# A change to a kernel

A Trainium2 kernel in raw Bass. Each change is traced through the code before it is run; then its result is given, and at the end why.

## The inputs

From the reference program:

~~~python
kernel_name = 'mk_adaln_ffn_d2_seqx_r8_19e266'
~~~

The reference program's inputs, by name, type and shape:

~~~text
x: float32 [16, 128, 128]
fside_BxSxS_0: float32 [16, 128, 128]
itok_B_18_1004: int32 [16]
itok_B_0_2: int32 [16]
L0_cond_Wq: float32 [128, 128]
L0_cond_bq: float32 [128]
L0_cond_Wk: float32 [128, 128]
L0_cond_bk: float32 [128]
L0_cond_Wv: float32 [128, 128]
L0_cond_bv: float32 [128]
L0_cond_Wo: float32 [128, 128]
L0_cond_bo: float32 [128]
L0_cond_b_prev: float32 [1, 1, 128]
L0_cond_b_self: float32 [1, 1, 128]
L0_ffn_gate_w: float32 [128, 24]
L0_ffn_gate_b: float32 [24]
L0_ffn_w1: float32 [24, 128, 512]
L0_ffn_b1: float32 [24, 512]
L0_ffn_w2: float32 [24, 512, 128]
L0_ffn_b2: float32 [24, 128]
L1_cond_W1: float32 [128, 32]
L1_cond_b1: float32 [32]
L1_cond_v: float32 [32]
L1_ffn_gate_w: float32 [8, 128]
L1_ffn_w_gate: float32 [8, 128, 176]
L1_ffn_w_up: float32 [8, 128, 176]
L1_ffn_w_down: float32 [8, 176, 128]
L1_ffn_sw_gate: float32 [128, 352]
L1_ffn_sw_up: float32 [128, 352]
L1_ffn_sw_down: float32 [352, 128]
~~~

## The kernel

This version passes the check below. Parts that the changes do not touch are left out, as marked.

~~~python
from contextlib import ExitStack
import concourse.bass as bass
from concourse import mybir
ALU = mybir.AluOpType
ACT = mybir.ActivationFunctionType
AX_X = mybir.AxisListType.X
F32 = mybir.dt.float32
BF16 = mybir.dt.bfloat16
I32 = mybir.dt.int32
U32 = mybir.dt.uint32
P = 128
B = 16
H = 16
DH = P // H
NG, NJ = 4, 4
SCALE = float(DH) ** -0.5
BIG = 1.0e30
E0, F0 = 24, 512
C0 = F0 // P
RUNS = B + 1
REGION = RUNS * P
RING = 4
PAD_TILES = RING - 1
ZERO_TILES = 12
MIN_TILES = B * P * 2 // P
MAX_TILES = B * P * 2 // P + E0 + PAD_TILES + 1
YROWS = MAX_TILES * P
E1, F1 = 8, 176
FS = 2 * F1
FR = F1 - P
NSH = [(0, 128), (128, 128), (256, 96)]
NS1 = len(NSH)
RW = P + 2
TILES1 = B * P * 2 // P + E1
RING1 = 10
FILL_TILES = 14
FILLS = 10
XS_TILES = FILLS * FILL_TILES
YS1 = B * P * 2
A1 = 32
ROUTE_SCALE = 2.5
BLK = 4
NB = B // BLK
W = BLK * P
def attention_moe_kernel(nc, a, out, at_dram, ids_dram, ys_dram, xs1_dram, ys1_dram):
    ctx = ExitStack()
    with ctx:
        def sb(name, shape, dt=F32):
            return ctx.enter_context(nc.sbuf_tensor(name, shape, dt))
        def bank(name):
            return ctx.enter_context(nc.psum_tensor(name, [P, 512], F32))
        def sem(name):
            return ctx.enter_context(nc.semaphore(name))
# ... lines 54 to 56 left out
        before = sb("before", [P, P], BF16)
# ... lines 58 to 91 left out
        woT, boR = rest_w[:, 0:P], rest_w[:, P:2 * P]
        gate0 = rest_w[:, 2 * P:2 * P + E0]
        biasB = rest_w[:, 2 * P + E0:3 * P + 2 * E0]
        bv_col, b1_col = (rest_w[:, 3 * P + 2 * E0 + n:3 * P + 2 * E0 + n + 1] for n in range(2))
        cbias = sb("cbias", [P, 3])
        second_w = sb("second_w", [P, A1 + E1 + 2 * FS + P])
        w1c = second_w[:, 0:A1]
        gate1T = second_w[:, A1:A1 + E1]
        wsg, wsu = (second_w[:, A1 + E1 + n * FS:A1 + E1 + (n + 1) * FS] for n in range(2))
        vB = second_w[0:A1, A1 + E1 + 2 * FS:]
        wgu1 = sb("wgu1", [P, E1, 2 * F1])
        wda1 = sb("wda1", [P, E1, P])
        wdb1 = sb("wdb1", [FR, E1, P])
        wsd = sb("wsd", [P, len(NSH), P])
        xfT = [sb(f"xfT{i}", [P, 2 * P]) for i in range(2)]
        kA = sb("kA", [P, P])
        qb, prod = (sb(n, [P, P]) for n in ("qb", "prod"))
        valid = poolbias
        cself, cdiff = sb("cself", [P, 1]), sb("cdiff", [P, 1])
        qexp = [sb(f"qexp{i}", [P, H, P]) for i in range(2)]
        v_third = sb("v_third", [P, NJ, P])
        v_room = [qexp[0][:, NJ:2 * NJ, :], qexp[1][:, NJ:2 * NJ, :], v_third[:, :, :]]
        v32 = [t.rearrange("p j (a c) -> p (j a) c", c=32) for t in v_room]
        v_flat = [t.rearrange("p j c -> p (j c)") for t in v_room]
        oT = qexp[0][:, 2 * NJ:2 * NJ + 2, :].rearrange("p g q -> p (g q)")
        kexp = [t[:, 3 * NJ:4 * NJ, :] for t in qexp]
        rowmask = sb("rowmask", [P, NG])
        mx = sb("mx", [P, H])
        ntop = sb("ntop", [P, H])
        sm = sb("sm", [P, H])
        nself = [sb(f"nself{i}", [P, H]) for i in range(2)]
# ... lines 123 to 229 left out
        pool_const = sem("pool_const")
        dve_const = sem("dve_const")
        cb_in_ps = sem("cb_in_ps")
        cb_ready = sem("cb_ready")
        wog_ready = sem("wog_ready")
        s_in = [sem(f"s_in{i}") for i in range(2)]
        t_in_ps = sem("t_in_ps")
        a_in_ps = sem("a_in_ps")
        qb_ready = sem("qb_ready")
        t1_ready = sem("t1_ready")
        mid_in_ps = sem("mid_in_ps")
        mid_read = sem("mid_read")
        z_in_ps = sem("z_in_ps")
        kqv_in_ps = sem("kqv_in_ps")
        kT_ready = sem("kT_ready")
        kA_ready = sem("kA_ready")
        rows_masked = sem("rows_masked")
        prod_ready = sem("prod_ready")
        qexp_pool = sem("qexp_pool")
        v_ready = sem("v_ready")
        shift_ready = sem("shift_ready")
        ws_ready = sem("ws_ready")
        top_ready = sem("top_ready")
        oT_ready = sem("oT_ready")
        v_zeroed = sem("v_zeroed")
        kexp_ready = sem("kexp_ready")
        exp_done = sem("exp_done")
        pT_in_ps = sem("pT_in_ps")
        pT_ready = sem("pT_ready")
        pv_done = sem("pv_done")
        att_ready = sem("att_ready")
        att_in_ps = sem("att_in_ps")
# ... lines 262 to 335 left out
        VW = DH + 1
        ps_ks, ps_k = psY[:, 0:P], psY[:, P:2 * P]
        ps_self = psY[:, 2 * P:2 * P + H]
        ps_rank, ps_tot = (psY[:, 2 * P + H + E0 * k:2 * P + H + E0 * (k + 1)] for k in range(2))
# ... lines 340 to 346 left out
        def place(g, t):
            return 2 * NG * (g // 2) + 2 * t + g % 2
        FIRST_CONSTS = 8
        CONSTS = 17
        ALL_CONSTS = CONSTS + 20
        CHAIN_TYPES = 13
        STEPS = B + 6
        FRONT_PE, FRONT_ACT, BACK_PE, BACK_ACT, BACK_DVE = 3, 3, 5, 4, 5
        LOADS = 6
        def active(i, lag):
            return 0 <= i - lag < B
        def atleast(eng, s, v):
            if v > 0:
                eng.wait_ge(s, v)
        def carry(eng):
            eng.sem_inc(carried, 1)
        block = ctx.enter_context(nc.Block())
        @block.sync
        def _(sp):
            def load(i):
                atleast(sp, mid_in_ps, i - 1)
                sp.dma_start(xfT[i % 2][:, :], a["xfT"][i]).then_inc(s_in[i % 2], 16)
# ... lines 369 to 385 left out
            def store(b):
                sp.wait_ge(a_ready, b + 1)
                sp.dma_start(at_dram[b], a_all[:, b, :]).then_inc(a_stored, 16)
            def keep_w2(e):
                for k in range(e, e + 2):
                    sp.dma_start(w2_all[:, k, :], a["L0_ffn_w2"][k]).then_inc(w2_in, 16)
            for i in range(4, LOADS):
                keep_w2(2 * (i - 4))
            sp.dma_start(b2_all, a["L0_ffn_b2"].unsqueeze(0).broadcast_to([P, E0, P])).then_inc(biases_in, 16)
            sp.wait_ge(pool_const, ALL_CONSTS)
            xs1_t = xs1_dram.rearrange("(g m p) d -> g p m d", p=P, m=FILL_TILES)
            for i in range(LOADS, B):
                load(i)
                store(i - LOADS)
                keep_w2(2 * (i - 4))
                sp.dma_start(xs1_t[i - LOADS], fill[:, :].unsqueeze(1).broadcast_to([P, FILL_TILES, RW])).then_inc(filled, 16)
            ys_t = ys_dram.rearrange("(j p) d -> p j d", p=P)
            for b in range(B - LOADS, B):
                for j in range((b - B + LOADS) * ZERO_TILES, MAX_TILES, 3 * ZERO_TILES) if b < B - LOADS + 3 else ():
                    sp.dma_start(ys_t[:, j:j + ZERO_TILES, :], zrow[:, :].unsqueeze(1).broadcast_to([P, ZERO_TILES, P])).then_inc(zeroed, 16)
                store(b)
            sp.wait_ge(plan_ready, 1)
            nl = sp.value_load(rounds[0:1, 0:1], min_val=MIN_TILES // RING - 1, max_val=MAX_TILES // RING - 1)
            w1_d = a["L0_ffn_w1"]
            def load_tile(j, r, wait):
                if wait is not None:
                    sp.wait_ge(gelu_done, C0 * wait)
                e = sp.value_load(table_i[0:1, bass.ds(j, 1)], min_val=0, max_val=E0 - 1)
                sp.dma_start(w1[r][:, :], w1_d[bass.ds(e, 1)].rearrange("o d f -> (o d) f")).then_inc(tile_in[r], 16)
            ys_t = ys_dram.rearrange("(j p) d -> j p d", p=P)
            BEHIND = RING
            def send(j, r):
                sp.wait_ge(y_ready, j + 1)
                sp.dma_start(ys_t[bass.ds(j, 1)].rearrange("o p d -> (o p) d"), yb[r][:, :]).then_inc(y_out[r], 16)
            def loads_and_sends(n):
                for r in ring:
                    load_tile(RING * n + r, r, RING * n + (r - RING + 1))
                    if not isinstance(n, int) or RING * n + r >= BEHIND:
                        send(RING * n + (r - BEHIND), (r - BEHIND) % RING)
# ... lines 425 to 457 left out
        def _(pool):
            g = nc.gpsimd
            def select(t, op, pattern, base, mult, fill):
                return g.affine_select(out=t, in_=t, compare_op=op, fill=fill, base=base, pattern=pattern,
                                       channel_multiplier=mult)
            steps = [0]
            def done(ins):
                steps[0] += 1
                ins.then_inc(pool_const, 1)
                pool.wait_ge(pool_const, steps[0])
            done(g.memset(ident[:, :], 0.0))
            done(select(ident[:, :], ALU.not_equal, [[-1, P]], 0, 1, 1.0))
# ... lines 470 to 494 left out
                if i == 1:
                    for k in range(2):
                        done(g.iota(rows[k][:, :, P:P + 1].bitcast(U32), pattern=[[2 * P, B], [0, 1]], base=k, channel_multiplier=2))
                    done(g.memset(fill[:, :], 0.0))
                    done(g.iota(fill[:, P:P + 1].bitcast(U32), pattern=[[0, 1]], base=YS1, channel_multiplier=1))
                    for t in range(8):
                        done(g.memset(pow8[0:1, t:t + 1], float(8 ** t)))
                    done(g.iota(region1[:, :], pattern=[[REGION, E1]], base=0, channel_multiplier=0, allow_small_or_imprecise_dtypes=True))
                    done(g.iota(held1[:, :], pattern=[[REGION, E1]], base=0, channel_multiplier=0, allow_small_or_imprecise_dtypes=True))
                    assert steps[0] == ALL_CONSTS
            def expand(b):
                if b == 0:
                    pool.wait_ge(rows_masked, 1)
                    pool.wait_ge(chain_c, 7)
                atleast(pool, a_in_ps, 4 * (b - 1))
                pool.wait_ge(kA_ready, b + 1)
                g.tensor_tensor(kexp[b % 2], kA[:, :].unsqueeze(1).broadcast_to([P, NG, P]),
                                rowmask[:, :].unsqueeze(2).broadcast_to([P, NG, P]), ALU.mult).then_inc(kexp_ready, 1)
                pool.wait_ge(qb_ready, b + 1)
                g.tensor_tensor(qexp[b % 2][:, 0:NJ, :], qb[:, :].unsqueeze(1).broadcast_to([P, NJ, P]),
                                headmask[:, :].unsqueeze(2).broadcast_to([P, NJ, P]), ALU.mult).then_inc(qexp_pool, 1)
            def send_tokens(b):
                pool.wait_ge(slots_ready, b + 1)
                g.tensor_copy(slots[:, b, :], slotf[:, b, :]).then_inc(slots_cast, 1)
                pool.wait_ge(slots_cast, b + 1)
                if b == 0:
                    pool.wait_ge(listed, 16 * (RUNS * E0 // (P // 2) + 1))
                for k in range(2):
                    g.indirect_dma_start(ids_dram.rearrange("r (t o) -> (r t) o", o=1), bass.IndirectOffsetOnAxis(ap=slots[:, b, k:k + 1], axis=0),
                                         tok[:, b:b + 1], None).then_inc(scattered, 16)
            for i in range(1, STEPS + 1):
                if active(i, 7):
                    send_tokens(i - 7)
                if active(i, 1):
                    expand(i - 1)
                second_layer_constants(i - 1)
            pool.wait_ge(plan_ready, 1)
            pool.wait_ge(scattered, 32 * B)
            g.indirect_dma_start(tile_ids[:, :], None, ids_dram,
                                 bass.IndirectOffsetOnAxis(ap=tile_list[:, 0:1], axis=0)).then_inc(rows_in, 16)
            def gather_tile(j, r, wait):
                if wait is not None:
                    pool.wait_ge(xT_in_ps, wait)
                g.tensor_copy(row_r[r][:, :], tile_rows[:, bass.ds(j, 1)]).then_inc(copied, 1)
                pool.wait_ge(copied, j + 1)
                carry(pool)
                g.indirect_dma_start(xt[r][:, :], None, at_dram.rearrange("b t d -> (b t) d"),
                                     bass.IndirectOffsetOnAxis(ap=row_r[r][:, 0:1], axis=0)).then_inc(xt_in[r], 16)
            pool.wait_ge(rows_ready, 1)
            pool.wait_ge(a_stored, 16 * B)
            for r in ring:
                gather_tile(r, r, None)
            nl = pool.value_load(rounds[0:1, 0:1], min_val=MIN_TILES // RING - 1, max_val=MAX_TILES // RING - 1)
            with pool.Fori(1, nl + 1) as n:
                for r in ring:
                    gather_tile(RING * n + r, r, RING * n + (r - RING + 1))
            gather_tile(RING * nl + RING, 0, RING * nl + 1)
            for r in ring:
                pool.wait_ge(y_out[r], 16)
            pool.wait_ge(yslot_ready, 1)
            for r in ring:
                pool.wait_ge(y_out[r], nl * 16 + 16)
            carry(pool)
            def collect(k):
                if k >= 2:
                    pool.wait_ge(x2_ready, k - 1)
                for t in range(BLK):
                    for s, y in ((0, y1), (1, y2)):
                        n = 2 * (BLK * k + t) + s
                        g.indirect_dma_start(y[k % 2][:, t, :], None, ys_dram,
                                             bass.IndirectOffsetOnAxis(ap=yslot[:, n:n + 1], axis=0)).then_inc(gathered[k % 2], 16)
            def send_rows(k):
                pool.wait_ge(b_act, BACK_ACT * k + 3)
                pool.wait_ge(b_dve, BACK_DVE * k + 5)
                for t in range(BLK):
                    b = BLK * k + t
                    for s in range(2):
                        g.indirect_dma_start(xs1_dram, bass.IndirectOffsetOnAxis(ap=places1[:, b, s:s + 1], axis=0),
                                             rows[s][:, b, :], None).then_inc(rows_sent, 16)
# ... lines 574 to 579 left out
            for j in range(TILES1):
                r = j % RING1
                pool.wait_ge(yb1_ready, j + 1)
                pool.wait_ge(xt1_in[r], 16 * (j // RING1 + 1))
                g.indirect_dma_start(ys1_dram, bass.IndirectOffsetOnAxis(ap=xt1[r][:, P:P + 1].bitcast(U32), axis=0),
                                     yb1[r][:, :], None, bounds_check=YS1 - 1, oob_is_err=False).then_inc(y1_sent[r], 16)
        @block.tensor
        def _(pe):
# ... lines 588 to 592 left out
            def scores(b, g):
                if not 0 <= b < B:
                    return
                if g == 0:
                    pe.wait_ge(qexp_pool, b + 1)
                    pe.wait_ge(kexp_ready, b + 1)
                atleast(pe, exp_done, 4 * b + (g - 1))
                pe.matmul(psA[g % 2][:, :], qexp[b % 2][:, g, :], kexp[b % 2].rearrange("p g k -> p (g k)"), start=True, stop=True).then_inc(a_in_ps, 1)
            def turned_weights(b, g):
                if not 0 <= b < B:
                    return
                pe.wait_ge(exp_done, 4 * b + (g + 1))
                atleast(pe, pT_ready, 4 * b + (g - 1))
                for j in range(NJ):
                    m = pe.transpose(psT[g % 2][:, j * P:(j + 1) * P], ps[g % 2][:, j, :], ident[:, :])
                m.then_inc(pT_in_ps, 1)
# ... lines 609 to 705 left out
            def transpose_tile(j, r, n):
                pe.wait_ge(xt_in[r], 16 * (n + 1))
                pe.transpose(banks[4 + r % 2][:, 0:P], xt[r][:, :], ident[:, :]).then_inc(xT_in_ps, 1)
            def up(j, r, n, first):
                pe.wait_ge(tile_in[r], 16 * (n + 1))
                pe.wait_ge(xT_ready, j + 1)
                for c in range(C0):
                    if not first or r > 0:
                        pe.wait_ge(gelu_done, C0 * (j - 1) + (c + 1))
                    pe.matmul(banks[c][:, 0:P], w1[r][:, c * P:(c + 1) * P], xT[r % 2][:, :], start=True, stop=True).then_inc(hid_in_ps, 1)
            def down(j, r):
                e = pe.value_load(table_i[0:1, bass.ds(j, 1)], min_val=0, max_val=E0 - 1)
                for c in range(C0):
                    pe.wait_ge(gelu_done, C0 * j + (c + 1))
                    m = pe.matmul(banks[6 + r % 2][:, 0:P], hT[r % 2][:, c, :],
                                  w2_all[:, bass.ds(e, 1), c * P:(c + 1) * P].rearrange("p o d -> p (o d)"), start=(c == 0), stop=(c == C0 - 1))
                m.then_inc(t_in_ps, 1)
            def round_of_tiles(n, first):
                for r in ring:
                    j = RING * n + r
                    up(j, r, n, first)
                    transpose_tile(j + 1, (r + 1) % RING, n + (r + 1) // RING)
                    if r > 0 or not first:
                        if not first or r >= 3:
                            pe.wait_ge(y_ready, j - 2)
                        down(j - 1, (r - 1) % RING)
# ... lines 732 to 791 left out
            def shared(k, c):
                n = NS1 * k + c
                f, m = NSH[c]
                up, down = (banks[2], banks[3]) if c != 1 else (pc[k % 2], pd[k % 2])
                if c == 1:
                    if k + 2 < NB:
                        pe.wait_ge(f_dve, k + 3)
                elif n > 0:
                    pe.wait_ge(hsh_ready, n - 1 if c == 2 else n)
                pe.matmul(up[0:m, :], wsg[:, f:f + m], plT[k % 2], start=True, stop=True)
                pe.matmul(down[0:m, :], wsu[:, f:f + m], plT[k % 2], start=True, stop=True).then_inc(gu_in_ps, 1)
            def shared_down(k):
                acc = pr[k % 2]
                pe.wait_ge(hsh_ready, NS1 * (k + 1))
                pe.wait_ge(b_act, BACK_ACT * k + 3)
                for t in range(BLK):
                    for c, (f, m) in enumerate(NSH):
                        y = pe.matmul(acc[:, t * P:(t + 1) * P], hsh[c][0:m, t * P:(t + 1) * P], wsd[0:m, c, :], start=(c == 0), stop=(c == NS1 - 1))
                y.then_inc(out_acc, 1)
# ... lines 811 to 823 left out
            def expert(j):
                if words[j // 8] is None:
                    words[j // 8] = pe.value_load(words1[0:1, j // 8:j // 8 + 1], min_val=0, max_val=8 ** 8 - 1)
                return (words[j // 8] // 8 ** (j % 8)) % 8
            def turn_tile1(j):
                r = j % RING1
                pe.wait_ge(xt1_in[r], 16 * (j // RING1 + 1))
                if j >= 2:
                    pe.wait_ge(xT1_ready, j - 1)
                pe.transpose(banks[j % 2][:, 0:P], xt1[r][:, 0:P], ident[:, :]).then_inc(xT1_in_ps, 1)
            def up1(j):
                e = expert(j)
                pe.wait_ge(xT1_ready, j + 1)
                if j >= 2:
                    pe.wait_ge(ht1_ready, j - 1)
                pe.matmul(banks[2 + j % 2][:, 0:2 * F1], xT1[j % 2][:, :], wgu1[:, bass.ds(e, 1), :].rearrange("p o f -> p (o f)"),
                          start=True, stop=True).then_inc(gu1_in_ps, 1)
            def turn_hidden1(j):
                pe.wait_ge(ht1_ready, j + 1)
                if j >= 2:
                    pe.wait_ge(hT1_ready, j - 1)
                for c in range(2):
                    m = pe.transpose(banks[4 + j % 2][:, c * P:(c + 1) * P], ht1[j % 2][:, c * P:(c + 1) * P], ident[:, :])
                m.then_inc(hT1_in_ps, 1)
            def down1(j):
                e = expert(j)
                pe.wait_ge(hT1_ready, j + 1)
                if j >= 2:
                    pe.wait_ge(yb1_ready, j - 1)
                y = banks[6 + j % 2][:, 0:P]
                pe.matmul(y, hT1[j % 2][:, 0:P], wda1[:, bass.ds(e, 1), :].rearrange("p o d -> p (o d)"), start=True, stop=False)
                pe.matmul(y, hT1[j % 2][0:FR, P:2 * P], wdb1[:, bass.ds(e, 1), :].rearrange("p o d -> p (o d)"), start=False, stop=True).then_inc(y1_in_ps, 1)
# ... lines 856 to 868 left out
        def _(act):
            s = nc.scalar
            def weights(b, g):
                if not 0 <= b < B:
                    return
                act.wait_ge(top_ready, 4 * b + (g + 1))
                atleast(act, pT_in_ps, 4 * b + (g - 1))
                for t in range(NG):
                    h = place(g, t)
                    m = s.activation(ps[g % 2][:, t, :], psA[g % 2][:, t * P:(t + 1) * P], ACT.Exp, bias=ntop[:, h:h + 1])
                m.then_inc(exp_done, 1)
            def keep_turned(b, g):
                if not 0 <= b < B:
                    return
                act.wait_ge(pT_in_ps, 4 * b + (g + 1))
                atleast(act, pv_done, 4 * b + (g - 1))
                s.activation(pT[g % 2][:, :], psT[g % 2][:, :], ACT.Identity).then_inc(pT_ready, 1)
            for i in range(1, STEPS):
                weights(i - 3, 3)
                if active(i, 3):
                    act.wait_ge(shift_ready, i - 2)
                    atleast(act, att_ready, i - 4)
                    s.activation(ws[(i - 3) % 2][:, :], sm[:, :], ACT.Exp).then_inc(ws_ready, 1)
                keep_turned(i - 3, 2)
                weights(i - 2, 0)
                if active(i, 1):
                    if i == 1:
                        act.wait_ge(v_zeroed, 3)
                        act.wait_ge(chain_c, 4)
                    act.wait_ge(z_in_ps, i)
                    atleast(act, pv_done, 4 * (i - 3))
                    s.activation(v32[(i - 1) % 3][:, :, 0:VW], ps_v1, ACT.Identity, scale=keymask[:, i - 1:i]).then_inc(v_ready, 1)
                keep_turned(i - 3, 3)
                weights(i - 2, 1)
                if active(i, 1):
                    if i == 1:
                        act.wait_ge(cb_ready, 1)
                    act.wait_ge(q_in_ps, i)
                    atleast(act, qexp_pool, i - 1)
                    atleast(act, prod_ready, i - 1)
                    s.activation(qb[:, :], ps_q, ACT.Identity, bias=cbias[:, 2:3]).then_inc(qb_ready, 1)
                keep_turned(i - 2, 0)
                weights(i - 2, 2)
                if active(i, 3):
                    act.wait_ge(pv_done, 4 * (i - 2))
                    atleast(act, mid_in_ps, i - 1)
                    s.activation(oT, psO[:, 0:2 * P], ACT.Identity).then_inc(oT_ready, 1)
                if active(i, 4):
                    if i == 4:
                        act.wait_ge(w_rest, 16 * 2)
                    act.wait_ge(att_in_ps, i - 3)
                    atleast(act, kqv_in_ps, i - 1)
                    s.activation(attT[i % 2][:, :], ps_att, ACT.Identity, bias=bv_col).then_inc(attT_ready, 1)
                keep_turned(i - 2, 1)
            act.wait_ge(chain_l, 5 * B)
            s.activation(eg[:, :], gap[:, :], ACT.Exp).then_inc(gap_exp, 1)
            act.wait_ge(gap_exp, 1)
            s.activation(gelu_warm[:, :], eg[:, 0:1], ACT.Gelu)
            act.wait_ge(plan_ready, 1)
            nl = act.value_load(rounds[0:1, 0:1], min_val=MIN_TILES // RING - 1, max_val=MAX_TILES // RING - 1)
            def round_of_tiles(n, first):
                for r in ring:
                    j = RING * n + r
                    for c in range(C0):
                        act.wait_ge(hid_in_ps, C0 * j + (c + 1))
                        if c == 0:
                            if not first or r >= 2:
                                act.wait_ge(t_in_ps, RING * n + (r - 1))
                        s.activation(hT[r % 2][:, c, :], banks[c][:, 0:P], ACT.Gelu,
                                     bias=w1[r][:, F0 + c:F0 + c + 1]).then_inc(gelu_done, 1)
# ... lines 939 to 942 left out
            def front(k, stage):
                if stage == 0:
                    act.wait_ge(f_pe, FRONT_PE * k + 1)
                    s.activation(x2T, pc[k % 2][:, :], ACT.Identity).then_inc(f_act, 1)
                if stage == 1:
                    act.wait_ge(f_pe, FRONT_PE * k + 2)
                    s.activation(th[:, :], pd[k % 2][0:A1, :], ACT.Tanh, bias=b1_col[0:A1]).then_inc(f_act, 1)
                if stage == 2:
                    act.wait_ge(f_dve, k + 1)
                    for t in range(BLK):
                        m = s.activation(pe_[:, t, :], ms[:, t, :], ACT.Exp, bias=nm[:, t:t + 1], accum_out=psum_[:, t:t + 1])
                    m.then_inc(f_act, 1)
# ... lines 955 to 968 left out
            def shared(k, c):
                n, m = NS1 * k + c, NSH[c][1]
                act.wait_ge(gu_in_ps, n + 1)
                if n >= 2:
                    act.wait_ge(hsh_ready, n - 1)
                s.activation(sg[n % 2][0:m, :], (banks[2] if c != 1 else pc[k % 2])[0:m, :], ACT.Silu).then_inc(silu_done, 1)
# ... lines 975 to 995 left out
        def _(dve):
            v = nc.vector
            class Chain:
                def __init__(self, s, per):
                    self.s, self.per, self.k, self.base = s, per, 0, 0
                def start(self, b):
                    self.base, self.k = self.per * b, 0
                def add(self, ins):
                    self.k += 1
                    assert self.k <= self.per
                    ins.then_inc(self.s, 1)
                def link(self, ins):
                    self.add(ins)
                    dve.wait_ge(self.s, self.base + self.k)
                def join(self):
                    dve.wait_ge(self.s, self.base + self.k)
            cc = Chain(chain_c, 26)
            cc.start(0)
            v.memset(ps_v1[:, :, DH:VW], 1.0).then_inc(dve_const, 1)
            for t in v32:
                v.memset(t, 0.0).then_inc(v_zeroed, 1)
            dve.wait_ge(pool_const, FIRST_CONSTS)
            v.tensor_copy(ind_order[:, :].rearrange("p (a t g) -> p t a g", a=2, g=2), ind[:, :].rearrange("p (t a g) -> p t a g", a=2, g=2)).then_inc(dve_const, 1)
            dve.wait_ge(w_att, 16 * 2)
            dve.wait_ge(cb_in_ps, 1)
            v.tensor_tensor(cbias[:, 0:1], psY[:, 0:1], cols[:, 2:3], ALU.add)
            v.tensor_tensor(cbias[:, 1:2], psY[:, 1:2], cols[:, 2:3], ALU.add)
            v.tensor_tensor(cbias[:, 2:3], psY[:, 2:3], cols[:, 3:4], ALU.add).then_inc(cb_ready, 1)
            dve.wait_ge(cb_ready, 1)
            cc.add(v.tensor_tensor(cdiff[:, :], cbias[:, 1:2], cbias[:, 0:1], ALU.subtract))
            cc.link(v.tensor_copy(lens[:, :], lens_i))
            cc.add(v.tensor_scalar(haslen[:, :], lens[:, :], 1.0, -1.0, ALU.is_ge, ALU.mult))
            cc.add(v.tensor_scalar(keymask[:, :], lens[:, :], iota_p[:, 0:1], None, ALU.is_gt))
            cc.link(v.tensor_reduce(rowmask[:, :], ind[:, :].rearrange("p (g j) -> p g j", g=NG), AX_X, ALU.add))
            v.tensor_scalar(rowmask[:, :], rowmask[:, :], 0.0, None, ALU.is_gt).then_inc(rows_masked, 1)
            cc.add(v.tensor_tensor(valid[:, 0:2, :], iota_k[:, :].unsqueeze(1).broadcast_to([P, 2, P]),
                                   lens[:, 0:2].unsqueeze(2).broadcast_to([P, 2, P]), ALU.is_lt))
            cc.link(v.tensor_reduce(headmask[:, :], ind[:, :].rearrange("p (g j) -> p j g", g=NG), AX_X, ALU.add))
            def types_constants():
                cc.link(v.tensor_copy(types[:, :], types_i))
                cc.add(v.tensor_tensor(valid[:, 2:, :], iota_k[:, :].unsqueeze(1).broadcast_to([P, B - 2, P]),
                                       lens[:, 2:].unsqueeze(2).broadcast_to([P, B - 2, P]), ALU.is_lt))
                cc.add(v.tensor_scalar(is_pre[:, :], types[:, :], 0.0, None, ALU.is_equal))
                cc.link(v.tensor_scalar(is_post[:, :], types[:, :], 1.0, None, ALU.is_equal))
                cc.link(v.tensor_tensor(tmp_b[:, :], is_pre[:, :], is_post[:, :], ALU.add))
                cc.link(v.tensor_scalar(is_cloze[:, :], tmp_b[:, :], -1.0, 1.0, ALU.mult, ALU.add))
                assert cc.k == CHAIN_TYPES
                cc.add(v.tensor_scalar(tmp_c[:, 0:1], iota_p[:, 0:1], 1.0, None, ALU.add))
                cc.link(v.tensor_scalar(tmp_c[:, 1:2], iota_p[:, 0:1], -1.0, float(P), ALU.mult, ALU.add))
                cc.link(v.tensor_scalar(count[:, :], is_cloze[:, :], float(P - 1), None, ALU.mult))
                cc.link(v.scalar_tensor_tensor(out=count[:, :], in0=is_pre[:, :], scalar=tmp_c[:, 0:1], in1=count[:, :], op0=ALU.mult, op1=ALU.add))
                cc.link(v.scalar_tensor_tensor(out=count[:, :], in0=is_post[:, :], scalar=tmp_c[:, 1:2], in1=count[:, :], op0=ALU.mult, op1=ALU.add))
            cq, cn, cm, cl, cr = (Chain(x, y) for x, y in ((chain_q, 1), (chain_n, 3), (chain_m, 4), (chain_l, 5), (chain_r, 3)))
            hd = lambda t: t.rearrange("p (h d) -> p h d", h=H)
            def below_maximum(b, g):
                if not 0 <= b < B:
                    return
                ofg = lambda t: t[:, :].rearrange("p (a t o) -> p a o t", a=2, t=NG)[:, g // 2, g % 2, :]
                view = psA[g % 2][:, :].rearrange("p (t k) -> p t k", t=NG)
                if g == 0:
                    cm.start(b)
                dve.wait_ge(a_in_ps, 4 * b + (g + 1))
                atleast(dve, exp_done, 4 * b + (g - 1))
                cm.link(v.tensor_reduce(ofg(mx), view, AX_X, ALU.max, negate=True))
                v.tensor_tensor(ofg(ntop), ofg(mx), ofg(nself[b % 2]), ALU.min).then_inc(top_ready, 1)
            def attended(i):
                b = i - 3
                dve.wait_ge(mid_in_ps, i)
                if active(i, 1):
                    v.tensor_scalar(nself[(i - 1) % 2][:, :], ps_self, haslen[:, i - 1:i], None, ALU.mult)
                if active(i, 3):
                    cn.start(b)
                    o = ps_o.rearrange("p (h c) -> p h c", h=H)
# ... lines 1069 to 1073 left out
                v.engine_nop().then_inc(mid_read, 1)
                if active(i, 3):
                    cn.join()
                    atleast(dve, att_in_ps, b - 1)
                    v.tensor_tensor(hd(att[b % 2][:, :]), hd(t2[:, :]), rec[:, :].unsqueeze(2).broadcast_to([P, H, DH]), ALU.mult).then_inc(att_ready, 1)
            def pick_stages(b):
                lg = a_lg[:, b, P:P + E0]
                cl.start(b)
                dve.wait_ge(a_ready, b + 1)
                cl.link(v.max(top8[:, :], lg))
                cl.add(v.max_index(topi[:, :], top8[:, :], lg))
                cl.link(v.tensor_tensor(gap[:, b:b + 1], top8[:, 1:2], top8[:, 0:1], ALU.subtract))
                cl.link(v.tensor_copy(topf[:, :], topi[:, 0:2]))
                cl.link(v.tensor_tensor(onehot[:, b, :, :], iota_e[:, :].unsqueeze(1).broadcast_to([P, 2, E0]),
                                        topf[:, :].unsqueeze(2).broadcast_to([P, 2, E0]), ALU.is_equal))
                v.tensor_tensor(picked[b % 2][:, :], onehot[:, b, 0, :], onehot[:, b, 1, :], ALU.add).then_inc(picks_ready, 1)
            for i in range(1, STEPS):
                if 1 <= i - 1 <= B + 2:
                    attended(i - 1)
                below_maximum(i - 2, 0)
                if active(i, 6):
                    pick_stages(i - 6)
                below_maximum(i - 2, 1)
                if active(i, 3):
                    b = i - 3
                    dve.wait_ge(ws_ready, b + 1)
                    v.tensor_tensor(hd(t1[:, :]), hd(ps_vs[b % 2]), ws[b % 2][:, :].unsqueeze(2).broadcast_to([P, H, DH]), ALU.mult).then_inc(t1_ready, 1)
                if active(i, 1):
                    cq.start(i - 1)
                    dve.wait_ge(kqv_in_ps, i)
                    cq.add(v.tensor_tensor(cself[:, :], cdiff[:, :], ps_k[:, 0:1], ALU.subtract))
                    atleast(dve, kexp_ready, i - 1)
                    v.scalar_tensor_tensor(out=kA[:, :], in0=ps_k, scalar=ps_k[:, 0:1], in1=valid[:, i - 1, :],
                                           op0=ALU.subtract, op1=ALU.mult).then_inc(kA_ready, 1)
                if i == 4:
                    v.tensor_copy(wog[:, P:P + E0], ps_wog)
                    v.tensor_tensor(biasB[:, P:P + E0], ps_lb, biasB[:, P:P + E0], ALU.add).then_inc(wog_ready, 1)
                    dve.wait_ge(wog_ready, 1)
                if active(i, 5):
                    dve.wait_ge(kqv_in_ps, i)
                    v.tensor_tensor(a_lg[:, i - 5, :], ps_a, biasB, ALU.add).then_inc(a_ready, 1)
                if active(i, 6):
                    cr.start(i - 6)
                    dve.wait_ge(kqv_in_ps, i)
                    cr.add(v.tensor_tensor(rank[:, :], ps_rank, held[:, :], ALU.add))
                    cr.add(v.tensor_tensor(held[:, :], ps_tot, held[:, :], ALU.add))
                if active(i, 1):
                    cq.join()
                    dve.wait_ge(qb_ready, i)
                    atleast(dve, mid_in_ps, i - 1)
                    v.scalar_tensor_tensor(out=prod[:, :], in0=ps_ks, scalar=cself[:, 0:1], in1=qb[:, :],
                                           op0=ALU.add, op1=ALU.mult).then_inc(prod_ready, 1)
                below_maximum(i - 2, 2)
                if active(i, 6):
                    cr.join()
                    cr.link(v.tensor_tensor(rsel[:, :, :], onehot[:, i - 6, :, :], rank[:, :].unsqueeze(1).broadcast_to([P, 2, E0]), ALU.mult))
                    v.tensor_reduce(slotf[:, i - 6, :], rsel[:, :, :], AX_X, ALU.add).then_inc(slots_ready, 1)
                below_maximum(i - 2, 3)
                if active(i, 2):
                    atleast(dve, ws_ready, i - 2)
                    dve.wait_ge(top_ready, 4 * (i - 1))
                    v.tensor_tensor(sm[:, :], ntop[:, :], nself[i % 2][:, :], ALU.subtract).then_inc(shift_ready, 1)
                if i == 1:
                    types_constants()
                    dve.wait_ge(pool_const, CONSTS)
            ct = Chain(chain_t, 40)
            ct.start(0)
            cr.start(B - 1)
            cr.k = 3
            cr.join()
            ct.link(v.scalar_tensor_tensor(out=nti[:, :], in0=held[:, :], scalar=float(P - 1), in1=region_of[:, :], op0=ALU.add, op1=ALU.subtract))
            ct.link(v.tensor_scalar(nti[:, :], nti[:, :], 7, None, ALU.arith_shift_right))
            ct.link(v.tensor_copy(ntf[:, :], nti[:, :]))
            ct.link(v.tensor_tensor_scan(incl[:, :], ones_e[:, :], ntf[:, :], 0.0, ALU.mult, ALU.add))
            ct.add(v.tensor_tensor(excl[:, :], incl[:, :], ntf[:, :], ALU.subtract))
            ct.link(v.tensor_scalar(below[:, :], incl[:, :], iota_p[:, 0:1], None, ALU.is_le))
            ct.add(v.tensor_reduce(ej[:, :], below[:, :], AX_X, ALU.add))
            ct.link(v.tensor_tensor(under[:, :], below[:, :], incl[:, :], ALU.mult))
            ct.link(v.tensor_reduce(tj[:, :], under[:, :], AX_X, ALU.max))
            ct.link(v.tensor_tensor(tj[:, :], iota_p[:, :], tj[:, :], ALU.subtract))
            ct.link(v.scalar_tensor_tensor(out=tj[:, :], in0=ej[:, :], scalar=float(RUNS), in1=tj[:, :], op0=ALU.mult, op1=ALU.add))
            ct.add(v.tensor_scalar(table[:, 0:1], ej[:, :], float(E0 - 1), None, ALU.min))
# ... lines 1156 to 1165 left out
            ct.link(v.tensor_tensor(g2[:, :], g1[:, :], eg[:, :], ALU.mult))
            ct.link(v.scalar_tensor_tensor(out=ybase[:, :], in0=excl[:, :], scalar=float(P), in1=region_of[:, :], op0=ALU.mult, op1=ALU.subtract))
            ct.link(v.tensor_tensor(ysel[:, :, :, :].rearrange("p b k e -> p (b k) e"), onehot[:, :, :, :].rearrange("p b k e -> p (b k) e"),
                                    ybase[:, :].unsqueeze(1).broadcast_to([P, 2 * B, E0]), ALU.mult))
            ct.link(v.tensor_reduce(yoff[:, :, :].rearrange("p b k -> p (b k)"), ysel[:, :, :, :].rearrange("p b k e -> p (b k) e"), AX_X, ALU.add))
            ct.link(v.tensor_tensor(yslotf[:, :, :], slotf[:, :, :], yoff[:, :, :], ALU.add))
# ... lines 1172 to 1176 left out
            def take_xT(j, r, first):
                dve.wait_ge(xT_in_ps, j + 1)
                if not first or j >= 2:
                    dve.wait_ge(hid_in_ps, C0 * (j - 1))
                v.tensor_copy(xT[r % 2][:, :], banks[4 + r % 2][:, 0:P]).then_inc(xT_ready, 1)
            def take_y(j, r, n):
                e = dve.value_load(table_i[0:1, bass.ds(j, 1)], min_val=0, max_val=E0 - 1)
                dve.wait_ge(t_in_ps, j + 1)
                atleast(dve, y_out[r], 16 * n)
                v.tensor_tensor(yb[r][:, :], banks[6 + r % 2][:, 0:P], b2_all[:, bass.ds(e, 1), :].rearrange("p o d -> p (o d)"),
                                ALU.add).then_inc(y_ready, 1)
            def round_of_tiles(n):
                first = isinstance(n, int) and n == 0
                for r in ring:
                    j = RING * n + r
                    take_xT(j + 1, (r + 1) % RING, first)
                    if r > 0 or not first:
                        take_y(j - 1, (r - 1) % RING, n - 1 if r == 0 else n)
# ... lines 1195 to 1206 left out
            dve.wait_ge(ht1_zero, 2)
            across = lambda t: t[:, :].unsqueeze(1).broadcast_to([P, B, P])
            along = lambda t: t[:, :].unsqueeze(2).broadcast_to([P, B, P])
            cx.link(v.tensor_tensor(poolbias[:, :, :], across(prebias), along(is_pre), ALU.mult))
            for mask, kind in ((postbias, is_post), (clozebias, is_cloze)):
                cx.link(v.tensor_tensor(term, across(mask), along(kind), ALU.mult))
                cx.link(v.tensor_tensor(poolbias[:, :, :], poolbias[:, :, :], term, ALU.add))
            def mixing(k):
                blk = slice(BLK * k, BLK * (k + 1))
                dve.wait_ge(gathered[k % 2], 16 * 2 * BLK * (k // 2 + 1))
                dve.wait_ge(xr_in[k % 2], 16 * (k // 2 + 1))
# ... lines 1218 to 1229 left out
            def cond(k, stage):
# ... lines 1231 to 1237 left out
                if stage == 2:
                    dve.wait_ge(f_act, FRONT_ACT * k + 3)
                    cx.link(v.tensor_tensor(sc_[:, :], psum_[:, :], count[:, blk], ALU.mult))
                    cx.link(v.reciprocal(rs_[:, :], sc_[:, :]))
                    v.tensor_tensor(pn[:, :, :], pe_[:, :, :], rs_[:, :].unsqueeze(2).broadcast_to([P, BLK, P]), ALU.mult).then_inc(b_dve, 1)
                if stage == 3:
                    dve.wait_ge(b_pe, bp + 4)
# ... lines 1245 to 1250 left out
                    v.tensor_tensor(ls10[:, :, E1:E1 + 2], top1[:, :, 0:2], top1[:, :, 0:1].broadcast_to([P, BLK, 2]), ALU.subtract)
                    v.tensor_tensor(ls10[:, :, 0:E1], l8[:, :, :], top1[:, :, 0:1].broadcast_to([P, BLK, E1]), ALU.subtract).then_inc(b_dve, 1)
                    cx.join()
                    cx.link(v.tensor_copy(topf1[:, :, :], topi1[:, :, 0:2]))
# ... lines 1255 to 1282 left out
            def shared(k, c):
                n, m = NS1 * k + c, NSH[c][1]
                dve.wait_ge(silu_done, n + 1)
                if k > 0:
                    dve.wait_ge(out_acc, k)
                v.tensor_tensor(hsh[c][0:m, :], sg[n % 2][0:m, :], (banks[3] if c != 1 else pd[k % 2])[0:m, :], ALU.mult).then_inc(hsh_ready, 1)
            def shared_sum(k):
                blk = slice(BLK * k, BLK * (k + 1))
                dve.wait_ge(out_acc, k + 1)
                v.tensor_tensor(x2[:, blk, :], pr[k % 2][:, :].rearrange("p (b d) -> p b d", b=BLK), x2[:, blk, :], ALU.add).then_inc(shared_in, 1)
# ... lines 1293 to 1329 left out
            def turned1(j):
                dve.wait_ge(xT1_in_ps, j + 1)
                if j >= 2:
                    dve.wait_ge(gu1_in_ps, j - 1)
                v.tensor_copy(xT1[j % 2][:, :], banks[j % 2][:, 0:P]).then_inc(xT1_ready, 1)
            def hidden1(j):
                dve.wait_ge(silu1_done, j + 1)
                if j >= 2:
                    dve.wait_ge(hT1_in_ps, j - 1)
                v.tensor_tensor(ht1[j % 2][:, 0:F1], sg1[j % 2][:, :], banks[2 + j % 2][:, F1:2 * F1], ALU.mult).then_inc(ht1_ready, 1)
            def result1(j):
                r = j % RING1
                dve.wait_ge(y1_in_ps, j + 1)
                if j >= RING1:
                    dve.wait_ge(y1_sent[r], 16 * (j // RING1))
                dve.wait_ge(xt1_in[r], 16 * (j // RING1 + 1))
                v.tensor_scalar(yb1[r][:, :], banks[6 + j % 2][:, 0:P], xt1[r][:, P + 1:P + 2], None, ALU.mult).then_inc(yb1_ready, 1)
# ... lines 1347 to 1362 left out
_INS = ['x', 'xfT', 'first_w', 'ints', 'rest_w', 'second_w', 'wgu1', 'wsd', 'L0_cond_Wo', 'L0_ffn_w1', 'L0_ffn_w2', 'L0_ffn_b2', 'L1_ffn_w_down']
def kernel(**inputs):
# ... lines 1365 to 1391 left out
    for name in _INS:
        v = _np.ascontiguousarray(laid[name])
        arrays[f"in_{name}_dram"] = v
        aps[name] = nc.dram_tensor(f"in_{name}_dram", v.shape, _mybir.dt.from_np(v.dtype), kind="ExternalInput").ap()
    out = nc.dram_tensor("out_0_dram", (B, P, P), F32, kind="ExternalOutput").ap()
    at = nc.dram_tensor("attention_output", (B, P, P), F32, kind="Internal").ap()
    ids = nc.dram_tensor("expert_tokens", (E0 * RUNS, P), F32, kind="Internal").ap()
    ys = nc.dram_tensor("expert_outputs", (YROWS, P), F32, kind="Internal").ap()
    xs1 = nc.dram_tensor("layer1_rows", (XS_TILES * P, RW), F32, kind="Internal").ap()
    ys1 = nc.dram_tensor("layer1_outputs", (YS1, P), F32, kind="Internal").ap()
# ... lines 1402 to 1405 left out
~~~

## The check

Each version is built for the chip and then run in the instruction-level simulator with its race detector on. The run must end, and the outputs must be finite and agree with the reference within bounds. A version can fail by a data race, a semaphore race, a deadlock, NaN or inf, wrong values, a read of memory that it has not written, or a refusal by the build. The simulator fills memory that was never written with NaN and refuses most reads of bytes that still belong to an earlier tile. The race detector takes semaphore waits and drains, with what follows from them, as order. Queue order serves between TensorE's matmuls and transposes, except in the row-tile case below; on another engine it does not order a compute instruction's write after an earlier compute instruction's read, whatever the distance. It also counts as data races, when nothing orders them, two engines on one PSUM bank and 32-partition quadrant, reads included; two matmuls from different row tiles of one tiling mode into one bank and quadrant; and two Pool instructions in which different Q7 cores both read or both write the same 16 partitions, the cores being counted from each operand's start partition. A wait on an engine's compute instruction covers its earlier compute instructions. Most reads of SBUF or PSUM bytes last written under another tensor's name are refused, padding included.

## Change 1, to the kernel above

~~~diff
--- before.py
+++ after.py
@@ -104,7 +104,6 @@
         wdb1 = sb("wdb1", [FR, E1, P])
         wsd = sb("wsd", [P, len(NSH), P])
         xfT = [sb(f"xfT{i}", [P, 2 * P]) for i in range(2)]
-        kA = sb("kA", [P, P])
         qb, prod = (sb(n, [P, P]) for n in ("qb", "prod"))
         valid = poolbias
         cself, cdiff = sb("cself", [P, 1]), sb("cdiff", [P, 1])
@@ -242,7 +241,7 @@
         z_in_ps = sem("z_in_ps")
         kqv_in_ps = sem("kqv_in_ps")
         kT_ready = sem("kT_ready")
-        kA_ready = sem("kA_ready")
+        kexp_zeroed = sem("kexp_zeroed")
         rows_masked = sem("rows_masked")
         prod_ready = sem("prod_ready")
         qexp_pool = sem("qexp_pool")
@@ -507,9 +506,6 @@
                     pool.wait_ge(rows_masked, 1)
                     pool.wait_ge(chain_c, 7)
                 atleast(pool, a_in_ps, 4 * (b - 1))
-                pool.wait_ge(kA_ready, b + 1)
-                g.tensor_tensor(kexp[b % 2], kA[:, :].unsqueeze(1).broadcast_to([P, NG, P]),
-                                rowmask[:, :].unsqueeze(2).broadcast_to([P, NG, P]), ALU.mult).then_inc(kexp_ready, 1)
                 pool.wait_ge(qb_ready, b + 1)
                 g.tensor_tensor(qexp[b % 2][:, 0:NJ, :], qb[:, :].unsqueeze(1).broadcast_to([P, NJ, P]),
                                 headmask[:, :].unsqueeze(2).broadcast_to([P, NJ, P]), ALU.mult).then_inc(qexp_pool, 1)
@@ -908,7 +904,6 @@
                     atleast(act, prod_ready, i - 1)
                     s.activation(qb[:, :], ps_q, ACT.Identity, bias=cbias[:, 2:3]).then_inc(qb_ready, 1)
                 keep_turned(i - 2, 0)
-                weights(i - 2, 2)
                 if active(i, 3):
                     act.wait_ge(pv_done, 4 * (i - 2))
                     atleast(act, mid_in_ps, i - 1)
@@ -919,6 +914,7 @@
                     act.wait_ge(att_in_ps, i - 3)
                     atleast(act, kqv_in_ps, i - 1)
                     s.activation(attT[i % 2][:, :], ps_att, ACT.Identity, bias=bv_col).then_inc(attT_ready, 1)
+                weights(i - 2, 2)
                 keep_turned(i - 2, 1)
             act.wait_ge(chain_l, 5 * B)
             s.activation(eg[:, :], gap[:, :], ACT.Exp).then_inc(gap_exp, 1)
@@ -1014,6 +1010,8 @@
             v.memset(ps_v1[:, :, DH:VW], 1.0).then_inc(dve_const, 1)
             for t in v32:
                 v.memset(t, 0.0).then_inc(v_zeroed, 1)
+            for t in kexp:
+                v.memset(t, 0.0).then_inc(kexp_zeroed, 1)
             dve.wait_ge(pool_const, FIRST_CONSTS)
             v.tensor_copy(ind_order[:, :].rearrange("p (a t g) -> p t a g", a=2, g=2), ind[:, :].rearrange("p (t a g) -> p t a g", a=2, g=2)).then_inc(dve_const, 1)
             dve.wait_ge(w_att, 16 * 2)
@@ -1102,9 +1100,6 @@
                     cq.start(i - 1)
                     dve.wait_ge(kqv_in_ps, i)
                     cq.add(v.tensor_tensor(cself[:, :], cdiff[:, :], ps_k[:, 0:1], ALU.subtract))
-                    atleast(dve, kexp_ready, i - 1)
-                    v.scalar_tensor_tensor(out=kA[:, :], in0=ps_k, scalar=ps_k[:, 0:1], in1=valid[:, i - 1, :],
-                                           op0=ALU.subtract, op1=ALU.mult).then_inc(kA_ready, 1)
                 if i == 4:
                     v.tensor_copy(wog[:, P:P + E0], ps_wog)
                     v.tensor_tensor(biasB[:, P:P + E0], ps_lb, biasB[:, P:P + E0], ALU.add).then_inc(wog_ready, 1)
@@ -1133,6 +1128,16 @@
                     atleast(dve, ws_ready, i - 2)
                     dve.wait_ge(top_ready, 4 * (i - 1))
                     v.tensor_tensor(sm[:, :], ntop[:, :], nself[i % 2][:, :], ALU.subtract).then_inc(shift_ready, 1)
+                if active(i, 1):
+                    b = i - 1
+                    if i == 1:
+                        dve.wait_ge(kexp_zeroed, 2)
+                    atleast(dve, a_in_ps, 4 * (b - 1))
+                    for n in range(NG):
+                        own = slice(32 * n, 32 * (n + 1))
+                        m = v.scalar_tensor_tensor(out=kexp[b % 2][own, n, :], in0=ps_k[own, :], scalar=ps_k[own, 0:1], in1=valid[own, b, :],
+                                                   op0=ALU.subtract, op1=ALU.mult)
+                    m.then_inc(kexp_ready, 1)
                 if i == 1:
                     types_constants()
                     dve.wait_ge(pool_const, CONSTS)
~~~

### Trace

1. The hunks, in order:
   - The SBUF tensor `kA` [P, P] goes.
   - The semaphore `kA_ready` goes and `kexp_zeroed` comes.
   - Pool's `expand` loses the `kA_ready` wait and the product that wrote `kexp[b % 2]` and incremented `kexp_ready`.
   - On ScalarE, `weights(i - 2, 2)` moves from before the `oT` and `attT` copies to after them.
   - DVE gains two memsets of the `kexp` views.
   - DVE loses the `kA` write and the `kexp_ready` wait before it.
   - DVE gains, after `below_maximum(i - 2, 3)` and `sm`, four writes `kexp[b % 2][own, n, :]` that read `ps_k` (bank psY), with one `kexp_ready` increment.

2. Values. The old block was `kA[p,k] * rowmask[p,g]`. `rowmask` sums `ind` over the four heads of group g and tests for > 0. With DH = 8 and consecutive heads, group g is partitions 32g to 32g+31. The new writes fill (32n..32n+31, n, :) for n = 0..3, and the memset leaves zero elsewhere. The lines that build `ind` are left out. Under the consecutive layout that `(g j)` implies, both forms give one matrix.

3. Initialised bytes. `kexp[0]` and `kexp[1]` are columns 12..15 of `qexp[i]`. `v_room` takes 4..7, `oT` takes 8..9 of `qexp[0]`, and Pool's `qexp` write takes 0..3. Nothing printed overlaps 12..15. The memsets name the same tensors as the reader. At i = 1, `dve.wait_ge(kexp_zeroed, 2)` orders both memsets before the first quadrant write, and later writes to `kexp[1]` inherit that wait.

4. Operand rules. For n = 2, the output, `ps_k[64:96, :]`, the scalar `ps_k[64:96, 0:1]` and `valid[64:96, b, :]` all start in quadrant 2. Each instruction has one PSUM tensor input, and the pointer scalar does not count as a second, as the Trainium skill states under PSUM. There are not two SBUF tensor inputs, so the cross-quadrant hang does not arise. The output is fp32 in SBUF.

5. `kexp` between DVE and PE. `scores(b, 0)` waits `kexp_ready >= b + 1`. The increment sits on the fourth write, and a wait on it covers the three earlier ones and the memsets. For reuse at b = 2, `atleast(dve, a_in_ps, 4)` covers the four matmuls of b = 0. At b = 15 the wait is 56, which covers b = 13. Both directions are ordered.

6. Is `valid` ready? At b = 0, the later `cc.link` of `headmask` waits for the whole chain, so `valid[:, 0:2]` is complete. `valid[:, 2:]` is written in `types_constants` at i = 1 and followed by links. The first read of index 2 is at i = 3. Ordered.

7. Pool. `expand(0)` keeps `rows_masked` and `chain_c` 7, which still have their increments. `qb` is guarded by `qb_ready`, and its rewrite waits `qexp_pool`. The `kA_ready` wait protected only `kA`. Removing the `kexp` operation leaves the `qexp` write with its own `a_in_ps` wait.

8. Does the moved `weights(i - 2, 2)` close a cycle? It now stands behind `pv_done >= 4(i-2)`, `mid_in_ps >= i-1` and `att_in_ps >= i-3`. At i = 5 these are 12, 4 and 2. `pv_done` 12 concerns b = 2, whose last turned block ScalarE copies earlier in the loop by `keep_turned(2, 3)`. `att_in_ps` 2 needs `att_ready` from `attended(4)`, at the start of DVE's loop 5. DVE's `below_maximum(3, 3)` needs `exp_done` 14, which is `weights(3, 1)`, still earlier. PE's `scores(4, 0)` needs `exp_done` 15, the moved group. A cycle would arise if PE placed that call before the attention transpose of b = 1. The PE step loop is left out, and nothing printed shows such an order.

9. Does the new DVE block deadlock? At loop i it needs `kqv_in_ps` i and `a_in_ps` 4(i-2), both already passed in that loop. No new unmet wait appears.

10. Bank psY. It holds `ps_ks`, `ps_k`, `ps_self`, `ps_rank` and `ps_tot`. Before the change, DVE's reads of `ps_k`, `ps_rank`, `ps_tot` and `ps_ks` in loop i all came at or before the `prod` instruction, so `prod_ready` = i covered them. Now `ps_k` is read after `prod`, `below_maximum(i-2, 2)`, `below_maximum(i-2, 3)` and `sm`. No later DVE increment except `kexp_ready` covers that read until the next loop's increments.

11. Who writes psY after `prod`? `ps_self` lies there, and `attended(i)` waits `mid_in_ps` i and reads it into `nself`. It is therefore PE's product from `prod`, which `prod_ready` = i releases. At i = 3, DVE posts `prod_ready` 3, then waits for `a_in_ps` 7 and 8 and computes two maxima before reading `ps_k`. PE may start the middle matmul of step 3 once `prod_ready` is 3 and `oT_ready` allows. That matmul writes bank psY, all quadrants, while DVE reads columns 128..255 of it. The columns differ, but the Trainium skill's PSUM page says that a different address in the same bank and quadrant still collides.

12. Is there another order? It exists only if PE issues `scores(i-1, 0)`, which waits `kexp_ready` i, before that middle matmul. The PE step order is among the left-out lines. The ScalarE move issues `oT` ahead of exponent group 2, the group that `scores(i-1, 0)` waits for. That helps only if the middle matmuls come before those scores, so it points to the unordered arrangement. The next kqv products are less exposed: if they wait for `mid_read` i, that increment follows the `kexp` block in DVE's program. That wait is not printed either.

13. Weighing. Values, initialisation, operand rules and the `kexp` handshake hold. The riskiest access is the late `ps_k` read, which leaves the cover of `prod_ready`. No printed line orders PE's `ps_self` write after it. The forecast is a data race on psY between PE and DVE, with real uncertainty because a left-out PE order could close it through `kexp_ready`.

Verdict before the run: it fails with a data race (chance of passing: 42 in 100).

### Result

The version failed with a data race.

~~~text
PsumBankConflict: PSUM bank conflict (core 0): PE WRITE(bank4) and the earlier DVE READ(bank4) both use PSUM bank 4, partitions 0-31, and nothing orders them: the earlier instruction is DVE instruction #21 and engine PE is only synchronized with DVE instructions through #20.
Prior Instruction I-6626 : DVE TensorScalarPtr wait:S[kexp_zeroed]>=2 out=[dt.float32@qexp0_set+1536:[[2048, 32], [1, 128]]] in=[dt.float32@bank4_set+128:[[512, 32], [1, 128]], dt.float32@bank4_set+128:[[512, 32], [1, 1]], dt.float32@poolbias_set:[[2048, 32], [1, 128]]] op0=AluOpType.subtract reverse0=False op1=AluOpType.mult reverse1=False apply_transpose=False is_tensor_scalar_addr=False is_scalar_tensor_tensor=True is_tensor_tensor_scan=False negate_second_output=False 
Current Instruction I-1933 :  PE Matmult out=[dt.float32@bank4_set+256:[[512, 128], [1, 16]]] in=[dt.float32@ind_order_set:[[16, 128], [1, 16]], dt.float32@prod_set:[[128, 128], [1, 128]]] start_tensor_calc=True stop_tensor_calc=True tile_size=(128, 128) tile_position=(0, 0)  update:S[mid_in_ps]++1
~~~

## Trying a fix

Step 11 found it. Prior line: `kexp_zeroed>=2` and partitions 0-31 mark loop 1's `n = 0` write, DVE #21; bank4 is psY. Current line: PE's `mid_in_ps` matmul, reading `prod`. The reads must precede `prod_ready`; the old `kA` position supplies that.

~~~diff
--- before.py
+++ after.py
@@ -1101,4 +1101,13 @@
                     dve.wait_ge(kqv_in_ps, i)
                     cq.add(v.tensor_tensor(cself[:, :], cdiff[:, :], ps_k[:, 0:1], ALU.subtract))
+                    b = i - 1
+                    if i == 1:
+                        dve.wait_ge(kexp_zeroed, 2)
+                    atleast(dve, a_in_ps, 4 * (b - 1))
+                    for n in range(NG):
+                        own = slice(32 * n, 32 * (n + 1))
+                        m = v.scalar_tensor_tensor(out=kexp[b % 2][own, n, :], in0=ps_k[own, :], scalar=ps_k[own, 0:1], in1=valid[own, b, :],
+                                                   op0=ALU.subtract, op1=ALU.mult)
+                    m.then_inc(kexp_ready, 1)
                 if i == 4:
                     v.tensor_copy(wog[:, P:P + E0], ps_wog)
@@ -1129,14 +1138,4 @@
                     dve.wait_ge(top_ready, 4 * (i - 1))
                     v.tensor_tensor(sm[:, :], ntop[:, :], nself[i % 2][:, :], ALU.subtract).then_inc(shift_ready, 1)
-                if active(i, 1):
-                    b = i - 1
-                    if i == 1:
-                        dve.wait_ge(kexp_zeroed, 2)
-                    atleast(dve, a_in_ps, 4 * (b - 1))
-                    for n in range(NG):
-                        own = slice(32 * n, 32 * (n + 1))
-                        m = v.scalar_tensor_tensor(out=kexp[b % 2][own, n, :], in0=ps_k[own, :], scalar=ps_k[own, 0:1], in1=valid[own, b, :],
-                                                   op0=ALU.subtract, op1=ALU.mult)
-                    m.then_inc(kexp_ready, 1)
                 if i == 1:
                     types_constants()
~~~

All four `ps_k` reads now precede `prod`, so `prod_ready` covers them before PE writes `ps_self`. The moved wait for `a_in_ps` 4(i-2) was already met by `below_maximum(i-3, 3)` in DVE's previous loop, so it cannot block. The counts of `kexp_ready` stay. The remaining risk is a hidden deadlock from the moved `weights(i - 2, 2)`, if left-out PE code issues `scores(i-1, 0)` before the attention transpose; that keeps the odds below certainty. Chance of passing: 80 in 100.

The patched version passed the check.

The pass confirms that the early position closes the race and, in the simulator, that the moved `weights(i - 2, 2)` closes no cycle; the patched version was not run on a chip. It is a cure: no wait is added. PE's wait on `prod_ready` is among the left-out lines; the message bears it out, since PE was synchronized with DVE through #20, which is `prod`. It gives up the late place of the `kexp` writes after `sm`, so `prod` now follows them in DVE's program. Directly before `cq.join()` would likewise precede `prod_ready`. The "must" of the try is too strict: a PE wait for `kexp_ready` before the `mid_in_ps` matmul would also order the pair, though whether it could block rests on the left-out PE order.

## Why change 1 failed

Two engines on one bank and quadrant need an order; the check states this rule. In the passing kernel the `kA` write, the last read of `ps_k`, stood ahead of `prod`, so `prod_ready` covered it. The Trainium skill's PSUM page says that a collision raises `PSUM_COLLISION` and can return wrong data to the reader, so a chip would be harmed whenever the two overlap in time.

The trace in hindsight. The forecast was right, by the real cause. Steps 10 and 11 decided it; step 11 traced i = 3, while the message reports i = 1.

Step 10 is false where it says "No later DVE increment except `kexp_ready` covers that read until the next loop's increments": in loop 1, `types_constants()` follows and increments `chain_c`, so the "only if" of step 12 is too narrow for that loop. Step 10's account of the state before the change holds for loops 1 to 16 only: loops 17 to 21 read `ps_rank` and `ps_tot` and issue no `prod`.

Steps 8 and 12 rested on the left-out PE order. The message settles step 12: nothing orders the pair. The patched version keeps the moved `weights(i - 2, 2)`, the memsets and the quadrant layout, so its pass settles the deadlock doubt of step 8 and the values of steps 2 and 3 in the simulator.

To carry over. When a DVE read of a PSUM bank moves later in the program, find the DVE semaphore that releases PE's next write to that bank and quadrant, and check that the read still precedes its increment, or that another wait orders that write after the read, even where the columns differ.
